# A change to a kernel

A Trainium2 kernel in Tile for eight cores. Each change is traced through the code before it is run; then its result is given, and at the end why.

## The inputs

From the reference program:

~~~python
kernel_name = 'mk_vit_tower_postln_d1_tok_img256_r4_00addf'
~~~

The reference program's inputs, by name, type and shape, before any split over the cores:

~~~text
x: bfloat16 [4, 64, 128, 64]
L0_tok_W: bfloat16 [64, 1152]
L0_attn_Wq: bfloat16 [64, 64]
L0_attn_bq: bfloat16 [64]
L0_attn_Wk: bfloat16 [64, 64]
L0_attn_bk: bfloat16 [64]
L0_attn_Wv: bfloat16 [64, 64]
L0_attn_bv: bfloat16 [64]
L0_attn_Wo: bfloat16 [64, 64]
L0_attn_bo: bfloat16 [64]
L0_ffn_sW1: bfloat16 [64, 64]
L0_ffn_sb1: bfloat16 [64]
L0_ffn_sW2: bfloat16 [64, 128]
L0_ffn_sb2: bfloat16 [128]
L0_ffn_sW3: bfloat16 [128, 64]
L0_ffn_sb3: bfloat16 [64]
L0_ffn_eW1: bfloat16 [4, 64, 128]
L0_ffn_eb1: bfloat16 [4, 128]
L0_ffn_eW2: bfloat16 [4, 128, 64]
L0_ffn_eb2: bfloat16 [4, 64]
L0_ffn_eW3: bfloat16 [4, 64, 64]
L0_ffn_eb3: bfloat16 [4, 64]
L0_ffn_gW: bfloat16 [64, 4]
L0_ffn_gb: bfloat16 [4]
~~~

## The kernel

This version passes the check below.

~~~python
import numpy as np
import ml_dtypes
import concourse.bass as bass
from concourse import mybir
F32 = mybir.dt.float32
BF = mybir.dt.bfloat16
I32 = mybir.dt.int32
AF = mybir.ActivationFunctionType
OP = mybir.AluOpType
AX = mybir.AxisListType
ET = mybir.EngineType
GROUPS = [list(range(8))]
SAFE = float((4 * 36) ** 2)
NC = 1184
def input_shard_spec():
    return {"x": (("core_a", "core_b"), None, None, "hbm")}
def _consts():
    c = np.zeros((128, NC), np.float32)
    c[:, 0:128] = np.eye(128)
    for q in range(2):
        r = slice(64 * q, 64 * q + 64)
        cen = np.eye(64) - 1.0 / 64
        c[r, 128 + 64 * q : 192 + 64 * q] = 1.0 / 64
        c[r, 256:320] = cen
        c[r, 320 + 64 * q : 384 + 64 * q] = cen
    f = np.arange(9)[:, None]
    l = np.arange(16)[None, :]
    ang = 2 * np.pi * f * l / 16
    d = np.concatenate([np.cos(ang), -np.sin(ang)], 0) / 4
    for g in range(2):
        c[32 * g : 32 * g + 18, 448:464] = d
    for h in range(4):
        for e in range(16):
            c[16 * h + e, 464 + 32 * h + e] = 1
            c[32 * h + e, 736 + h] = 1
        c[32 * h + 16 : 32 * h + 18, 740] = 1
        c[32 * h : 32 * h + 32, 741 + h % 2] = 1
    c[0:64, 592:656] = np.eye(64)
    c[0:64, 656:720] = np.eye(64)
    t = np.where(np.arange(4)[None, :] < np.arange(4)[:, None], -1e-37, 0.0)
    t[np.arange(4), np.arange(4)] = 3e38
    c[:, 720:736] = t.reshape(1, 16)
    return c.astype(ml_dtypes.bfloat16)
def kernel(tc, ins, outs):
    nc = tc.nc
    out = outs[0]
    x = ins["x"]
    g_ = lambda n: ins["L0_" + n][(slice(None),) * len(ins["L0_" + n].shape)]
    cdram = nc.inline_tensor(_consts(), name="vt_consts")
    with (
        tc.sbuf_pool(name="sb", bufs=1) as sb,
        tc.sbuf_pool(name="wk", bufs=2) as wk,
        tc.sbuf_pool(name="pt", bufs=3) as ptp,
        tc.psum_pool(name="psS", bufs=2) as psS,
        tc.psum_pool(name="psA", bufs=2) as psA,
        tc.psum_pool(name="psM", bufs=2) as psM,
        nc.allow_non_contiguous_dma(reason="small weight layouts"),
        nc.allow_low_precision(reason="bf16 operands"),
        tc.manual_schedule(engines={ET.PE, ET.Activation, ET.DVE}),
    ):
        mm = nc.tensor.matmul
        nc.scalar.preload_act_table_set("natural_log_exp_and_others")
        Wt = sb.tile([128, 32, 64], BF, name="Wt")
        wr = g_("tok_W").rearrange("(g o) (r c) -> g r o c", g=2, c=64)
        dft = sb.tile([128, 16], BF, name="dft")
        xt = sb.tile([128, 72, 32], BF, name="xt")
        cst = sb.tile([128, NC], BF, name="cst")
        wq = sb.tile([64, 3, 64], BF, name="wq")
        bcol = sb.tile([64, 4], BF, name="bcol")
        col = lambda nm: g_(nm).rearrange("(c u) -> c u", u=1)
        nc.sync.dma_start(out=Wt[0:18], in_=wr[0])
        nc.scalar.dma_start(out=Wt[32:50], in_=wr[1])
        nc.sync.dma_start(out=dft[:], in_=cdram[:, 448:464])
        nc.gpsimd.dma_start(out=cst[:, 464:743], in_=cdram[:, 464:743])
        for g in range(2):
            nc.sync.dma_start(out=xt[64 * g : 64 * g + 64, 0:64, :], in_=x[0, :, 64 * g : 64 * g + 64, :])
        nc.gpsimd.dma_start(out=bcol[:, 0:1], in_=col("attn_bq"))
        nc.gpsimd.dma_start(out=bcol[:, 1:2], in_=col("attn_bk"))
        for k, nm in enumerate(("attn_Wq", "attn_Wk", "attn_Wv")):
            nc.sync.dma_start(out=wq[:, k], in_=g_(nm)[:, :])
        bvb = sb.tile([128, 64], BF, name="bvb")
        nc.gpsimd.dma_start(out=bvb[:], in_=g_("attn_bv").partition_broadcast(128))
        nc.gpsimd.dma_start(out=bcol[:, 2:3], in_=col("attn_bo"))
        nc.sync.dma_start(out=cst[:, 0:448], in_=cdram[:, 0:448])
        warm = sb.tile([128, 512], BF, name="warm")
        nc.vector.memset(warm[:], 0.0)
        ident = cst[:, 0:128]
        VAR = cst[:, 128:256]
        CEN = cst[:, 256:320]
        CENB = cst[:, 320:448]
        EH = cst[0:64, 464:592]
        E2 = cst[0:64, 592:720]
        EYE = cst[0:64, 592:656]
        TIE = cst[:, 720:736]
        SEL = cst[:, 736:740]
        eps = sb.tile([128, 1], F32, name="eps")
        nc.vector.memset(eps[:], 1e-5)
        ones1 = sb.tile([1, 128], BF, name="ones1")
        nc.vector.memset(ones1[:], 1.0)
        pid = nc.vector.partition_id()
        pair, other = pid // 2, (pid + 1) % 2
        wo = sb.tile([64, 4, 32], BF, name="wo")
        nc.gpsimd.memset(wo[:], 0.0)
        V = [sb.tile([128, 2, 2, 4, 32], BF, name=f"V{s}") for s in range(2)]
        for s in range(2):
            nc.gpsimd.memset(V[s][:], 1.0)
        nc.sync.dma_start(out=wo[:, :, 0:16], in_=g_("attn_Wo").rearrange("o (h d) -> o h d", h=4))
        gW = sb.tile([128, 2, 2, 4], BF, name="gW")
        eW1 = sb.tile([128, 2, 4, 128], BF, name="eW1")
        sW1 = sb.tile([128, 2, 64], BF, name="sW1")
        sW2 = sb.tile([128, 2, 128], BF, name="sW2")
        W3 = sb.tile([128, 5, 64], BF, name="W3")
        gb = sb.tile([1, 2, 2, 4], BF, name="gb")
        b1r = sb.tile([4, 128], BF, name="b1r")
        b2r = sb.tile([2, 128], BF, name="b2r")
        sb2r = sb.tile([1, 128], BF, name="sb2r")
        b3 = sb.tile([1, 6, 64], BF, name="b3")
        eW2 = sb.tile([128, 4, 64], BF, name="eW2")
        for t in (W3, gW, eW1, sW1, sW2):
            nc.gpsimd.memset(t[:], 0.0)
        lo, hi = slice(0, 64), slice(64, 128)
        for e in range(2):
            nc.sync.dma_start(
                out=W3[64 * e : 64 * e + 64, e:4:2, :], in_=g_("ffn_eW3").rearrange("(p e) h o -> e h p o", p=2)[e]
            )
        nc.sync.dma_start(out=W3[:, 4, :], in_=g_("ffn_sW3")[:, :])
        nc.sync.dma_start(out=b3[:, 0:4, :], in_=g_("ffn_eb3").rearrange("(u e) o -> u e o", u=1))
        nc.sync.dma_start(out=b3[:, 4, :], in_=g_("ffn_sb3").rearrange("(u e) -> u e", u=1))
        nc.sync.dma_start(out=gW[lo, 0, 0, :], in_=g_("ffn_gW")[:, :])
        nc.sync.dma_start(out=gb[:, 0, 0, :], in_=g_("ffn_gb").rearrange("(u e) -> u e", u=1))
        nc.sync.dma_start(out=eW1[lo, 0], in_=g_("ffn_eW1").rearrange("e f h -> f e h"))
        nc.sync.dma_start(out=sW1[lo, 0, :], in_=g_("ffn_sW1")[:, :])
        nc.sync.dma_start(out=bcol[:, 3:4], in_=col("ffn_sb1"))
        nc.sync.dma_start(out=b1r[:], in_=g_("ffn_eb1"))
        nc.sync.dma_start(out=b2r[:], in_=g_("ffn_eb2").rearrange("(p e) h -> p (e h)", p=2))
        nc.sync.dma_start(out=sb2r[:], in_=g_("ffn_sb2").rearrange("(u e) -> u e", u=1))
        nc.sync.dma_start(out=eW2[:], in_=g_("ffn_eW2").rearrange("e h g -> h e g"))
        nc.sync.dma_start(out=sW2[lo, 0, :], in_=g_("ffn_sW2")[:, :])
        nc.gpsimd.tensor_copy(b3[:, 5], b3[:, 4])
        nc.gpsimd.tensor_copy(gW[hi, 0, 1], gW[lo, 0, 0])
        nc.gpsimd.tensor_scalar(gW[:, 1], gW[:, 0], -1.0, None, OP.mult)
        nc.gpsimd.tensor_copy(gb[:, 0, 1], gb[:, 0, 0])
        nc.gpsimd.tensor_scalar(gb[:, 1], gb[:, 0], -1.0, None, OP.mult)
        nc.gpsimd.tensor_copy(eW1[hi, 1], eW1[lo, 0])
        nc.gpsimd.tensor_copy(sW1[hi, 1], sW1[lo, 0])
        nc.gpsimd.tensor_copy(sW2[hi, 1], sW2[lo, 0])
        pwarm = psS.tile([128, 2, 512], F32, name="S")
        for _ in range(9):
            mm(pwarm[:, 0], lhsT=warm[:, 0:128], rhs=warm[:], start=True, stop=True)
        Weff = sb.tile([128, 16, 64], BF, name="Weff")
        pw = [psM.tile([128, 512], F32, name="m") for g in range(2)]
        for oo in range(32):
            for d in range(2):
                for g in range(2):
                    mm(
                        pw[g][64 * d : 64 * d + 64, oo * 16 : oo * 16 + 16],
                        lhsT=Wt[32 * g : 32 * g + 18, oo, :],
                        rhs=dft[32 * g : 32 * g + 18, :],
                        start=True,
                        stop=True,
                    )
        nc.vector.tensor_copy(xt[0:64, 64:72, :], xt[64:128, 0:8, :])
        nc.vector.tensor_copy(xt[64:128, 64:72, :], xt[64:128, 63:64, :].to_broadcast([64, 8, 32]))
        wv_out = Weff[:].rearrange("p l (g o) -> p g o l", g=2)
        nc.vector.tensor_copy(wv_out[:, 0], pw[0][:].rearrange("p (o l) -> p o l", l=16))
        nc.scalar.copy(wv_out[:, 1], pw[1][:].rearrange("p (o l) -> p o l", l=16))
        pT = psS.tile([128, 2, 512], F32, name="S")
        for q in range(2):
            r = slice(64 * q, 64 * q + 64)
            mm(pT[r, 0, 0:128], lhsT=wq[:, 0], rhs=EH, start=True, stop=True)
            mm(pT[r, 0, 128:256], lhsT=wq[:, 1], rhs=EH, start=True, stop=True)
            mm(pT[r, 0, 256:320], lhsT=wq[:, 2], rhs=EYE, start=True, stop=True)
        WT = sb.tile([128, 384], BF, name="WT")
        nc.scalar.copy(WT[:, 0:320], pT[:, 0, 0:320])
        bqk = sb.tile([128, 7], F32, name="bqk")
        WqT, WkT, WvT, WoT = WT[:, 0:128], WT[:, 128:256], WT[:, 256:320], WT[:, 320:384]
        mm(pT[:, 0, 384:385], lhsT=EH, rhs=bcol[:, 0:1], start=True, stop=True)
        mm(pT[:, 0, 385:386], lhsT=EH, rhs=bcol[:, 1:2], start=True, stop=True)
        mm(pT[:, 0, 386:387], lhsT=E2, rhs=bcol[:, 2:3], start=True, stop=True)
        ph = [psA.tile([128, 512], F32, name="acc") for g in range(2)]
        for l in range(16):
            for q in range(2):
                for g in range(2):
                    t0 = l + 8 * q
                    mm(
                        ph[g][64 * q : 64 * q + 64, 0:128],
                        lhsT=Weff[64 * g : 64 * g + 64, l, :],
                        rhs=xt[64 * g : 64 * g + 64, t0 : t0 + 49 : 16, :],
                        start=l == 0,
                        stop=l == 15,
                    )
        nc.vector.tensor_copy(bqk[:, 0:3], pT[:, 0, 384:387])
        nc.vector.tensor_copy(bqk[:, 5:7], cst[:, 741:743])
        nc.vector.tensor_tensor(bqk[:, 3:5], bqk[:, 5:7], bqk[:, 0:1].to_broadcast([128, 2]), OP.mult)
        nc.vector.tensor_tensor(bqk[:, 1:2], bqk[:, 1:2], cst[:, 740:741], OP.add)
        hc = sb.tile([128, 32, 2, 4], BF, name="hc")
        hr = sb.tile([128, 32, 2, 4], BF, name="hr")
        for g in range(2):
            src = ph[g][:, 0:128].rearrange("p (m v) -> p m v", m=4)
            nc.vector.tensor_scalar(hc[:, :, g].rearrange("p v m -> p m v"), src, 1e4, -1e4, OP.min, OP.max)
            nc.scalar.activation(hr[:, :, g].rearrange("p v m -> p m v"), src, AF.Identity, bias=bqk[:, 2:3])
        hcf = hc[:].rearrange("p v g m -> p (v g m)")
        hrf = hr[:].rearrange("p v g m -> p (v g m)")
        hall = sb.tile([128, 8, 256], BF, name="hall")
        with tc.collective(replica_groups=GROUPS, shared_outs=[hall[:]], sems=1) as cc:
            (recv,) = cc.sems
            inc = cc.remote_dma_broadcast_einops(hall[:], hcf, remote_sem=recv, repeat="R p f -> S p R f")
            cc.wait_inc(recv, inc, acquire=[hall[:]])
        QT = sb.tile([128, 2, 2, 2, 128], BF, name="QT")
        KT = [sb.tile([128, 2, 2, 128], BF, name=f"KT{s}") for s in range(2)]
        def project(w, h, tile_view):
            for q in range(2):
                mm(tile_view(q), lhsT=w[64 * q : 64 * q + 64, :], rhs=h[64 * q : 64 * q + 64, :], start=True, stop=True)
        pq = psS.tile([128, 2, 512], F32, name="S")
        pk = [psM.tile([128, 256], F32, name="m") for q in range(2)]
        project(WqT, hcf, lambda q: pq[:, q, 0:256])
        project(WkT, hcf, lambda q: pk[q][:])
        def evac_q(eng, b, i):
            c = slice(128 * b, 128 * b + 128)
            if eng is nc.scalar:
                nc.scalar.activation(
                    QT[:, i, b], pq[:, :, c], AF.Identity, bias=bqk[:, 3 + i : 4 + i], scale=bqk[:, 5 + i : 6 + i]
                )
            else:
                nc.vector.tensor_scalar(
                    QT[:, i, b], pq[:, :, c], bqk[:, 5 + i : 6 + i], bqk[:, 3 + i : 4 + i], OP.mult, OP.add
                )
        def evac_k(s, q, src):
            nc.vector.tensor_scalar(
                KT[s][:, :, q, :], src.rearrange("p (b t) -> p b t", b=2), bqk[:, 1:2], None, OP.add
            )
        evac_q(nc.scalar, 0, 0)
        evac_k(0, 0, pk[0][:])
        evac_q(nc.vector, 0, 1)
        def project_v(s, h):
            pv = [psM.tile([128, 2, 64], F32, name="m") for q in range(2)]
            for b in range(2):
                for q in range(2):
                    r = slice(64 * q, 64 * q + 64)
                    mm(pv[q][:, b], lhsT=h[r, b * 128 : b * 128 + 128], rhs=WvT[r, :], start=True, stop=True)
            for q in range(2):
                nc.vector.tensor_tensor(
                    V[s][:, q, :, :, 0:16],
                    pv[q][:].rearrange("p b (h d) -> p b h d", h=4),
                    bvb[:].rearrange("p (h d) -> p h d", h=4).unsqueeze(1).to_broadcast([128, 2, 4, 16]),
                    OP.add,
                )
        def scores(S, b, s, q, kb, i):
            for j in range(2):
                r = slice(64 * j, 64 * j + 64)
                mm(
                    S[:, j, i * 256 : i * 256 + 256],
                    lhsT=KT[s][r, kb, q, :],
                    rhs=QT[r, i, b].rearrange("p q t -> p (q t)"),
                    start=True,
                    stop=True,
                )
        def av(acc, P, s, q, kb, heads, first, last):
            for h in heads:
                mm(
                    acc[32 * h : 32 * h + 32, 0:256],
                    lhsT=V[s][:, q, kb, h, :],
                    rhs=P[:, h // 2, (h % 2) * 256 : (h % 2) * 256 + 256],
                    start=first,
                    stop=last,
                )
        TILES = [(s, q, kb) for s in range(2) for q in range(2) for kb in range(2)]
        def new_s(b, t):
            S = psS.tile([128, 2, 512], F32, name="S")
            scores(S, b, *TILES[t], 0)
            return S
        def do_exp(S, between=None):
            P = ptp.tile([128, 2, 512], BF, name="P")
            for c in (slice(0, 256), slice(256, 512)) if between else (slice(0, 512),):
                nc.scalar.activation(P[:, :, c], S[:, :, c], AF.Exp, scale=0.25)
                if between:
                    between.pop(0)()
            return P
        U = [sb.tile([128, 8, 32], BF, name=f"U{b}") for b in range(2)]
        for b in range(2):
            nc.gpsimd.memset(U[b][:], 0.0)
        flat = out.rearrange("b t o -> (b t o)").rearrange("(r b p f) -> b p r f", r=8, b=2, p=64)
        class Tail:
            def __init__(self, b, A):
                self.b, self.A, self.last = b, A, b == 1
                self.h1 = [wk.tile([128, 2, 256], BF, name=f"h1{p}") for p in range(2)]
                self.h2 = [wk.tile([128, 256], BF, name=f"h2{p}") for p in range(2)]
                self.m1, self.m2, self.m3 = {}, {}, {}
                self.prod = [wk.tile([128, 4, 64], BF, name=f"prod{q}") for q in range(2)]
            def small(self, name, shape=(128, 2, 4)):
                t = wk.tile(list(shape), F32, name=name)
                setattr(self, name, t)
                return t
            def norm(self, fill=None):
                b, A = self.b, self.A
                fill = fill or [lambda: None] * 4
                T = wk.tile([128, 8, 32], F32, name="T")
                nc.vector.transpose(T[:].rearrange("p k r -> p (k r)"), A[:, 0:256])
                fill[0]()
                rec = wk.tile([128, 8], F32, name="rec")
                nc.vector.reciprocal(rec[:], T[:, :, 16])
                fill[1]()
                nc.vector.tensor_tensor(
                    U[b][:, :, 0:16], T[:, :, 0:16], rec[:].unsqueeze(2).to_broadcast([128, 8, 16]), OP.mult
                )
                fill[2]()
                self.aT = wk.tile([128, 256], BF, name="aT")
                nc.vector.transpose(self.aT[:], U[b][:].rearrange("p k r -> p (k r)"))
                fill[3]()
            def z(self):
                A, b = self.A, self.b
                for q in range(2):
                    r = slice(64 * q, 64 * q + 64)
                    mm(A[r, 256:384], lhsT=CEN[r, :], rhs=hrf[r, b * 128 : b * 128 + 128], start=True, stop=False)
                for q in range(2):
                    r = slice(64 * q, 64 * q + 64)
                    mm(A[r, 256:384], lhsT=WoT, rhs=self.aT[:, q * 128 : q * 128 + 128], start=False, stop=True)
                self.zs = wk.tile([128, 128], BF, name="zs")
                nc.vector.tensor_copy(self.zs[:], A[:, 256:384])
                self.sq = wk.tile([128, 128], BF, name="sq")
                nc.vector.tensor_tensor(self.sq[:], self.zs[:], self.zs[:], OP.mult)
            def var(self):
                mm(self.A[:, 384:512], lhsT=VAR, rhs=self.sq[:], start=True, stop=True)
            def ln(self):
                nc.scalar.activation(self.small("lnv", (128, 128))[:], self.A[:, 384:512], AF.Ln, bias=eps[:])
            def rs1(self):
                rstd = wk.tile([128, 128], BF, name="rstd")
                nc.scalar.activation(rstd[:], self.lnv[:], AF.Exp, scale=-0.5)
                self.yT = wk.tile([128, 128], BF, name="yT")
                nc.vector.tensor_tensor(self.yT[:], self.zs[:], rstd[:], OP.mult)
            def logits(self):
                lg = self.A[:, 0:16]
                mm(lg, lhsT=ones1[:], rhs=gb[:].rearrange("p s q e -> p (s q e)"), start=True, stop=False)
                mm(lg, lhsT=self.yT[:], rhs=gW[:].rearrange("p s q e -> p (s q e)"), start=False, stop=True)
            def l1(self, k):
                p, e = k // 2, k % 2
                if e == 0:
                    self.m1[p] = (
                        psS.tile([128, 2, 512], F32, name="S") if self.last else psM.tile([128, 2, 256], F32, name="m")
                    )
                for q in range(2):
                    mm(
                        self.m1[p][:, e, 128 * q : 128 * q + 128],
                        lhsT=eW1[:, q, k, :],
                        rhs=self.yT[:],
                        start=True,
                        stop=True,
                    )
            def ls1(self):
                self.s1 = self.m1[0][:, 1, 256:384] if self.last else self.A[:, 128:256]
                mm(self.s1, lhsT=sW1[:].rearrange("p q h -> p (q h)"), rhs=self.yT[:], start=True, stop=True)
            def relu(self, eng, dst, src, col):
                if eng is nc.scalar:
                    nc.scalar.activation(dst, src, AF.Relu, bias=b12[:, col : col + 1])
                else:
                    nc.vector.tensor_scalar(dst, src, b12[:, col : col + 1], 0.0, OP.add, OP.max)
            def e1(self, eng, k):
                self.relu(eng, self.h1[k // 2][:, k % 2], self.m1[k // 2][:, k % 2, 0:256], k)
            def es1(self, eng):
                self.sh1 = wk.tile([128, 128], BF, name="sh1")
                self.relu(eng, self.sh1[:], self.s1, 7)
            def g1(self):
                A = self.A
                lgs, nmx = self.small("lgs"), self.small("nmx", (128, 2))
                nc.vector.tensor_copy(lgs[:], A[:, 0:8].rearrange("p (q e) -> p q e", q=2))
                nc.vector.tensor_reduce(nmx[:], A[:, 8:16].rearrange("p (q e) -> p q e", q=2), AX.X, OP.min)
                nc.vector.tensor_tensor(self.small("t1")[:], lgs[:], bc(nmx), OP.add)
            def gex(self):
                nc.scalar.activation(self.small("ex")[:], self.t1[:], AF.Exp)
            def g2(self):
                lgs = self.lgs
                dl = self.small("dl", (128, 2, 4, 4))
                nc.vector.tensor_tensor(
                    dl[:],
                    lgs[:].unsqueeze(2).to_broadcast([128, 2, 4, 4]),
                    lgs[:].unsqueeze(3).to_broadcast([128, 2, 4, 4]),
                    OP.subtract,
                )
            def g3(self):
                nc.vector.tensor_reduce(self.small("sm", (128, 2))[:], self.ex[:], AX.X, OP.add)
                bt = self.small("bt", (128, 2, 16))
                nc.vector.tensor_tensor(
                    bt[:],
                    self.dl[:].rearrange("p q a b -> p q (a b)"),
                    TIE.unsqueeze(1).to_broadcast([128, 2, 16]),
                    OP.is_gt,
                )
                nc.vector.reciprocal(self.small("rs", (128, 2))[:], self.sm[:])
                nc.vector.tensor_reduce(
                    self.small("rk")[:], bt[:].rearrange("p q (a b) -> p q a b", a=4), AX.X, OP.add
                )
                nc.vector.scalar_tensor_tensor(self.small("t2")[:], self.ex[:], -1.0, bc(self.rs), OP.add, OP.mult)
            def geu(self):
                nc.scalar.activation(self.small("eu")[:], self.t2[:], AF.Exp)
            def g4(self):
                def f0():
                    nc.vector.scalar_tensor_tensor(
                        self.small("us")[:], self.rk[:], 2.0, self.eu[:], OP.is_lt, OP.mult
                    )
                def f1():
                    nc.vector.tensor_reduce(self.small("s2", (128, 2))[:], self.us[:], AX.X, OP.add)
                def f2():
                    nc.vector.reciprocal(self.small("r2", (128, 2))[:], self.s2[:])
                def f3():
                    nc.vector.tensor_tensor(self.small("wg")[:], self.us[:], bc(self.r2), OP.mult)
                return [f0, f1, f2, f3]
            def l2(self, p):
                if self.last:
                    self.m2[p] = psS.tile([128, 2, 512], F32, name="S")[:, 0, 0:256]
                else:
                    self.m2[p] = psM.tile([128, 256], F32, name="m")[:]
                for e in range(2):
                    mm(
                        self.m2[p][64 * e : 64 * e + 64],
                        lhsT=eW2[:, 2 * p + e, :],
                        rhs=self.h1[p][:, e],
                        start=True,
                        stop=True,
                    )
            def ls2(self):
                self.ms = psM.tile([128, 256], F32, name="m")[:] if self.last else self.A[:, 0:256]
                for q in range(2):
                    mm(self.ms[:, 128 * q : 128 * q + 128], lhsT=sW2[:, q, :], rhs=self.sh1[:], start=True, stop=True)
            def e2(self, eng, p):
                self.relu(eng, self.h2[p][:], self.m2[p], 4 + p)
            def es2(self, eng):
                self.sh2 = wk.tile([128, 256], BF, name="sh2")
                self.relu(eng, self.sh2[:], self.ms, 6)
            def l3(self, q):
                t = slice(q * 128, q * 128 + 128)
                if self.last and q == 1:
                    m3 = psS.tile([128, 2, 512], F32, name="S")
                    parts = [m3[:, p, 0:128] for p in range(2)]
                    for p in range(2):
                        bias = b3c[:, 2 * p : 2 * p + 2].rearrange("p e f -> p (e f)")
                        mm(parts[p], lhsT=ones1[:], rhs=bias, start=True, stop=False)
                else:
                    m3 = psM.tile([128, 256], F32, name="m")
                    parts = [m3[:, 128 * p : 128 * p + 128] for p in range(2)]
                    mm(m3[:], lhsT=ones1[:], rhs=b3c[:, 0:4].rearrange("p e f -> p (e f)"), start=True, stop=False)
                for p in range(2):
                    mm(
                        parts[p],
                        lhsT=self.h2[p][:, t],
                        rhs=W3c[:, 2 * p : 2 * p + 2].rearrange("p e f -> p (e f)"),
                        start=False,
                        stop=p == 1 or (self.last and q == 1),
                    )
                    self.m3[q, p] = parts[p].rearrange("p (e f) -> p e f", e=2)
                self.m3[q] = None if self.last and q == 1 else m3[:].rearrange("p (e f) -> p e f", e=4)
            def gate(self, eng, q, p=None):
                es = slice(0, 4) if p is None else slice(2 * p, 2 * p + 2)
                src = self.m3[q] if p is None else self.m3[q, p]
                if eng is nc.scalar:
                    for k, e in enumerate(range(es.start, es.stop)):
                        nc.scalar.activation(self.prod[q][:, e], src[:, k], AF.Copy, scale=self.wg[:, q, e : e + 1])
                else:
                    n = es.stop - es.start
                    nc.vector.tensor_tensor(
                        self.prod[q][:, es], src, self.wg[:, q, es].unsqueeze(2).to_broadcast([128, n, 64]), OP.mult
                    )
            def z2a(self, q):
                if self.last and q == 1:
                    self.z2 = {0: self.z2[0], 1: psM.tile([128, 64], F32, name="m")[:]}
                elif q == 0:
                    self.z2 = {k: self.A[:, 256 + 64 * k : 320 + 64 * k] for k in range(2)}
                mm(self.z2[q], lhsT=ones1[:], rhs=b3c[:, 4 + q], start=True, stop=False)
                mm(self.z2[q], lhsT=self.yT[:], rhs=CENB[:, 64 * q : 64 * q + 64], start=False, stop=False)
                mm(self.z2[q], lhsT=self.sh2[:, q * 128 : q * 128 + 128], rhs=W3c[:, 4], start=False, stop=False)
            def z2p(self, q, e0=0, e1=4, stop=True):
                for e in range(e0, e1):
                    mm(self.z2[q], lhsT=ident, rhs=self.prod[q][:, e], start=False, stop=stop and e == e1 - 1)
            def fin1(self):
                ss = self.small("ss", (128, 2))
                for q in range(2):
                    junk = self.small("junk", (128, 64))
                    if self.last and q == 1:
                        zc = self.small("zc", (128, 64))
                        nc.vector.tensor_copy(zc[:], self.z2[q])
                        nc.vector.scalar_tensor_tensor(
                            junk[:], zc[:], 1.0, zc[:], OP.mult, OP.mult, accum_out=ss[:, q : q + 1]
                        )
                    else:
                        nc.scalar.activation(junk[:], self.z2[q], AF.Square, accum_out=ss[:, q : q + 1])
            def fin2(self):
                nc.scalar.activation(self.small("l2_", (128, 2))[:], self.ss[:], AF.Ln, bias=eps[:], scale=1.0 / 64)
                nc.scalar.activation(self.small("rd", (128, 2))[:], self.l2_[:], AF.Exp, scale=-0.5)
            def fin3(self):
                mine = wk.tile([128, 2, 64], BF, name="mine")
                for q in range(2):
                    if self.last and q == 1:
                        nc.vector.tensor_scalar(mine[:, q], self.zc[:], self.rd[:, q : q + 1], None, OP.mult)
                    else:
                        nc.scalar.activation(mine[:, q], self.z2[q], AF.Copy, scale=self.rd[:, q : q + 1])
                every = wk.tile([64, 8, 256], BF, name="every")
                with tc.collective(replica_groups=GROUPS, shared_outs=[every[:]], sems=1) as cc:
                    (recv,) = cc.sems
                    inc = cc.remote_dma_broadcast_einops(
                        every[:],
                        mine[:].rearrange("p q f -> p (q f)"),
                        remote_sem=recv,
                        repeat="R (p i) f -> S p R (i f)",
                        sizes={"i": 2},
                    )
                    cc.wait_inc(recv, inc, acquire=[every[:]])
                nc.sync.dma_start(out=flat[self.b], in_=every[:])
        bc = lambda t: t[:].unsqueeze(2).to_broadcast([128, 2, 4])
        acc = [psA.tile([128, 512], F32, name="acc"), None]
        def busy(b, k):
            for _ in range(k):
                mm(acc[b][:, 256:384], lhsT=warm[:, 0:128], rhs=warm[:, 0:128], start=True, stop=True)
        hooks = {}
        mid = {}
        pre_exp = {}
        between = {0: [lambda: None] * 2}
        queue = [(b, t) for b in range(2) for t in range(8)]
        S = {}
        P = {}
        def new_tile(n):
            S[n] = new_s(*queue[n])
            scores(S[n], queue[n][0], *TILES[queue[n][1]], 1)
        def run(pre):
            busy(0, 9)
            new_tile(0)
            busy(0, 13)
            for i in range(2):
                evac_q(nc.vector, 1, i)
            new_tile(1)
            pre()
            for n in range(16):
                b, t = queue[n]
                for f in pre_exp.get(n, ()):
                    f()
                P[n] = do_exp(S[n], between.get(n))
                if acc[b] is None:
                    acc[b] = psA.tile([128, 512], F32, name="acc")
                if n + 2 < 16:
                    new_tile(n + 2)
                for f in mid.get(n, ()):
                    f()
                av(acc[b], P[n], *TILES[t], range(4), t == 0, t == 7)
                if t != 7:
                    for _ in range(2):
                        mm(acc[b][0:32, 0:256], lhsT=warm[:, 0:32], rhs=warm[:, 0:256], start=False, stop=False)
                for f in hooks.get(n, ()):
                    f()
        hp = sb.tile([128, 256], BF, name="hp")
        def partner_k():
            nc.vector.tensor_copy(
                hp[:],
                hall[:]
                .rearrange("p (b s) f -> p b s f", s=2)[:, bass.ds(pair, 1), bass.ds(other, 1), :]
                .rearrange("p a b f -> p (a b f)"),
            )
            for k, v in enumerate((QT[:, 0], QT[:, 1], KT[0][:])):
                squares(k, v)
            pk1 = [psM.tile([128, 256], F32, name="m") for q in range(2)]
            project(WkT, hp[:], lambda q: pk1[q][:])
            for q in range(2):
                evac_k(1, q, pk1[q][:])
            squares(3, KT[1][:])
        sqs = [sb.tile([128, 4, 128], BF, name=f"sqs{k}") for k in range(4)]
        flag = sb.tile([1, 1], I32, name="flag")
        def squares(k, src):
            v = src.rearrange("p b q t -> p (b q) t")
            nc.vector.tensor_tensor(sqs[k][:], v, v, OP.mult)
        nrm = sb.tile([128, 2, 4], BF, name="nrm")
        mxr = sb.tile([8, 1], BF, name="mxr")
        mxs = sb.tile([1, 8], F32, name="mxs")
        pn = []
        def check1():
            pn.append(psM.tile([128, 512], F32, name="m"))
            for blk in range(4):
                for i in range(2):
                    mm(pn[0][:, 4 * blk : 4 * blk + 4], lhsT=sqs[i][:, blk], rhs=SEL, start=i == 0, stop=i == 1)
            for k in range(2):
                for blk in range(4):
                    c = 16 + 4 * (4 * k + blk)
                    mm(pn[0][:, c : c + 4], lhsT=sqs[2 + k][:, blk], rhs=SEL, start=True, stop=True)
            nc.vector.tensor_reduce(nrm[:, 0], pn[0][:, 0:16].rearrange("p (t h) -> p h t", h=4), AX.X, OP.max)
            nc.vector.tensor_reduce(nrm[:, 1], pn[0][:, 16:48].rearrange("p (t h) -> p h t", h=4), AX.X, OP.max)
        def check2():
            mm(pn[0][0:8, 64:192], lhsT=nrm[:].rearrange("p a h -> p (a h)"), rhs=ident, start=True, stop=True)
            nc.vector.tensor_reduce(mxr[:], pn[0][0:8, 64:192], AX.X, OP.max)
        def check3():
            mm(pn[0][0:1, 192:200], lhsT=mxr[:], rhs=ident[0:8, 0:8], start=True, stop=True)
            nc.vector.tensor_copy(mxs[:], pn[0][0:1, 192:200])
            pr = sb.tile([1, 4], F32, name="pr")
            prm = sb.tile([1, 1], F32, name="prm")
            nc.vector.tensor_tensor_reduce(pr[:], mxs[:, 0:4], mxs[:, 4:8], 1.0, 0.0, OP.mult, OP.max, prm[:])
            nc.vector.tensor_scalar(flag[:], prm[:], SAFE, None, OP.is_le)
        b12 = sb.tile([128, 8], F32, name="b12")
        W3c = sb.tile([128, 5, 64], BF, name="W3c")
        b3c = sb.tile([1, 6, 64], BF, name="b3c")
        def ffn_prep():
            pb = psM.tile([128, 8], F32, name="m")
            mm(pb[:, 0:4], lhsT=b1r[:], rhs=ident[0:4, 0:4], start=True, stop=True)
            mm(pb[:, 4:6], lhsT=b2r[:], rhs=ident[0:2, 0:2], start=True, stop=True)
            mm(pb[:, 6:7], lhsT=sb2r[:], rhs=ones1[:, 0:1], start=True, stop=True)
            mm(pb[:, 7:8], lhsT=E2, rhs=bcol[:, 3:4], start=True, stop=True)
            nc.vector.tensor_copy(b12[:], pb[:])
        def centre(src, dst, n, p):
            half = src[:]
            w = 64
            while w > 1:
                w //= 2
                nxt = sb.tile([p, n, w], F32, name=f"cen{n}_{w}")
                nc.gpsimd.tensor_tensor(nxt[:], half[:, :, 0:w], half[:, :, w : 2 * w], OP.add)
                half = nxt[:]
            mean = sb.tile([p, n, 1], F32, name=f"mean{n}")
            nc.gpsimd.tensor_scalar(mean[:], half, -1.0 / 64, None, OP.mult)
            nc.gpsimd.tensor_tensor(dst[:], src[:], mean[:].to_broadcast([p, n, 64]), OP.add)
        centre(W3, W3c, 5, 128)
        centre(b3, b3c, 6, 1)
        def fallback():
            for b in range(2):
                for q2 in range(2):
                    mxp = wk.tile([128, 4, 2, 2], F32, name="fmx")
                    for s in range(2):
                        for h in range(4):
                            f = psM.tile([128, 512], F32, name="m")
                            r = slice(64 * (h // 2), 64 * (h // 2) + 64)
                            mm(
                                f[:],
                                lhsT=QT[r, h % 2, b, q2, :],
                                rhs=KT[s][r].rearrange("p b q t -> p (b q t)"),
                                start=True,
                                stop=True,
                            )
                            nc.vector.tensor_reduce(mxp[:, h, s], f[:].rearrange("p (b c) -> p b c", b=2), AX.X, OP.max)
                    mx = wk.tile([128, 4], F32, name="fm")
                    nc.vector.tensor_reduce(mx[:], mxp[:].rearrange("p h s u -> p h (s u)"), AX.X, OP.max)
                    hi = wk.tile([128, 4, 32], BF, name="fhi")
                    nc.vector.memset(hi[:], 0.0)
                    nc.vector.tensor_scalar(hi[:, :, 16], mx[:], -1.0, None, OP.mult)
                    nc.vector.scalar_tensor_tensor(hi[:, :, 17], mx[:], -1.0, hi[:, :, 16], OP.mult, OP.subtract)
                    f = psM.tile([128, 128], F32, name="m")
                    mm(f[:], lhsT=hi[:].rearrange("p h e -> p (h e)"), rhs=ident, start=True, stop=True)
                    for i in range(2):
                        nc.vector.scalar_tensor_tensor(
                            QT[:, i, b, q2], f[:], bqk[:, 5 + i : 6 + i], QT[:, i, b, q2], OP.mult, OP.add
                        )
            for t, (s, q, kb) in enumerate(TILES):
                p = wk.tile([128, 2, 512], BF, name="fP") if t < 7 else P[7]
                for i in range(2):
                    for j in range(2):
                        f = psM.tile([128, 256], F32, name="m")
                        r = slice(64 * j, 64 * j + 64)
                        mm(f[:], lhsT=KT[s][r, kb, q, :], rhs=QT[r, i, 0].rearrange("p q t -> p (q t)"), start=True, stop=True)
                        nc.scalar.activation(p[:, j, i * 256 : i * 256 + 256], f[:], AF.Exp, scale=0.25)
                if t < 7:
                    av(acc[0], p, s, q, kb, range(4), t == 0, False)
            for n in (8, 9):
                for i in range(2):
                    scores(S[n], queue[n][0], *TILES[queue[n][1]], i)
        def first():
            evac_k(0, 1, pk[1][:])
            project_v(0, hcf)
            po = psM.tile([128, 64], F32, name="m")
            mm(po[:], lhsT=wo[:].rearrange("p a b -> p (a b)"), rhs=CEN[0:64, :], start=True, stop=True)
            nc.vector.tensor_copy(WoT, po[:])
        ok = []
        def load_flag():
            ok.append(nc.values_load(flag[:], engines=[ET.PE, ET.Activation, ET.DVE], min_val=0, max_val=1))
        def guard():
            with tc.If(ok[0] < 1):
                fallback()
        V_, A_ = nc.vector, nc.scalar
        hooks[0] = [partner_k]
        hooks[1] = [lambda: project_v(1, hp[:])]
        hooks[3] = [check1]
        hooks[4] = [check2]
        hooks[5] = [check3]
        hooks[6] = [ffn_prep]
        mid[7] = [load_flag, guard]
        ta = []
        def begin():
            ta.append(Tail(0, acc[0]))
            ta[0].norm()
        hooks[7] = [begin]
        hooks[9] = [lambda: ta[0].z()]
        hooks[10] = [lambda: ta[0].var()]
        pre_exp[12] = [lambda: ta[0].ln()]
        between[12] = [lambda: ta[0].rs1(), lambda: None]
        def l1_first():
            a = ta[0]
            a.logits()
            a.g1()
            for k in range(2):
                a.l1(k)
            a.e1(V_, 0)
            a.g2()
            a.e1(V_, 1)
        def l1_second():
            a = ta[0]
            for k in range(2, 4):
                a.l1(k)
            a.ls1()
            a.e1(V_, 2)
            a.e1(V_, 3)
            a.es1(V_)
        def l2_all():
            a = ta[0]
            a.l2(0)
            a.g3()
            a.l2(1)
            a.ls2()
        hooks[12] = [l1_first]
        hooks[13] = [l1_second]
        hooks[14] = [l2_all]
        pre_exp[14] = [lambda: ta[0].gex()]
        run(first)
        a, t = ta[0], Tail(1, acc[1])
        a.geu()
        t.norm(a.g4())
        a.e2(A_, 0)
        a.e2(A_, 1)
        a.es2(A_)
        a.l3(0)
        a.l3(1)
        t.z()
        a.gate(A_, 0)
        a.gate(V_, 1)
        t.var()
        a.z2a(0)
        a.z2p(0)
        a.z2a(1)
        a.z2p(1)
        t.ln()
        t.rs1()
        t.logits()
        t.l1(0)
        t.l1(2)
        t.l1(1)
        t.ls1()
        t.l1(3)
        a.fin1()
        t.g1()
        t.e1(A_, 0)
        t.gex()
        t.e1(V_, 2)
        t.e1(A_, 1)
        t.g2()
        t.e1(V_, 3)
        t.es1(A_)
        a.fin2()
        t.g3()
        t.l2(0)
        t.e2(A_, 0)
        t.l2(1)
        t.ls2()
        t.geu()
        t.e2(V_, 1)
        for f in t.g4():
            f()
        t.es2(A_)
        a.fin3()
        t.l3(0)
        t.l3(1)
        t.z2a(0)
        t.z2a(1)
        t.gate(V_, 0)
        t.gate(A_, 1, 1)
        t.gate(V_, 1, 0)
        t.z2p(0)
        t.z2p(1, 2, 4, stop=False)
        t.z2p(1, 0, 2)
        t.fin1()
        t.fin2()
        t.fin3()
~~~

## The check

Each version is built for the chip and then run in the instruction-level simulator with its race detector on. The run must end, and the outputs must be finite and agree with the reference within bounds. A version can fail by a data race, a semaphore race, a deadlock, NaN or inf, wrong values, a read of memory that it has not written, or a refusal by the build. The simulator fills memory that was never written with NaN and refuses most reads of bytes that still belong to an earlier tile. Tile gives a tile its slot at its first write; tiles of one tag take their slots in the order in which the code first writes them, while other ready work may be reordered; a deadlock over slots is found when the kernel is built. The race detector takes semaphore waits and drains, with what follows from them, as order. Queue order serves between TensorE's matmuls and transposes, except in the row-tile case below; on another engine it does not order a compute instruction's write after an earlier compute instruction's read, whatever the distance. It also counts as data races, when nothing orders them, two engines on one PSUM bank and 32-partition quadrant, reads included; two matmuls from different row tiles of one tiling mode into one bank and quadrant; and two Pool instructions in which different Q7 cores both read or both write the same 16 partitions, the cores being counted from each operand's start partition. A wait on an engine's compute instruction covers its earlier compute instructions. Most reads of SBUF or PSUM bytes last written under another tensor's name are refused, padding included.

## Change 1, to the kernel above

~~~diff
--- before.py
+++ after.py
@@ -56,7 +56,7 @@
         tc.psum_pool(name="psM", bufs=2) as psM,
         nc.allow_non_contiguous_dma(reason="small weight layouts"),
         nc.allow_low_precision(reason="bf16 operands"),
-        tc.manual_schedule(engines={ET.PE, ET.Activation, ET.DVE}),
+        tc.manual_schedule(engines={ET.PE, ET.Activation, ET.DVE, ET.Pool}),
     ):
         mm = nc.tensor.matmul
         nc.scalar.preload_act_table_set("natural_log_exp_and_others")
@@ -99,6 +99,7 @@
         nc.vector.memset(ones1[:], 1.0)
         pid = nc.vector.partition_id()
         pair, other = pid // 2, (pid + 1) % 2
+        U = [sb.tile([128, 8, 32], BF, name=f"U{b}") for b in range(2)]
         wo = sb.tile([64, 4, 32], BF, name="wo")
         nc.gpsimd.memset(wo[:], 0.0)
         V = [sb.tile([128, 2, 2, 4, 32], BF, name=f"V{s}") for s in range(2)]
@@ -116,7 +117,7 @@
         sb2r = sb.tile([1, 128], BF, name="sb2r")
         b3 = sb.tile([1, 6, 64], BF, name="b3")
         eW2 = sb.tile([128, 4, 64], BF, name="eW2")
-        for t in (W3, gW, eW1, sW1, sW2):
+        for t in (W3, gW, eW1, sW1, sW2, *U):
             nc.gpsimd.memset(t[:], 0.0)
         lo, hi = slice(0, 64), slice(64, 128)
         for e in range(2):
@@ -136,17 +137,11 @@
         nc.sync.dma_start(out=sb2r[:], in_=g_("ffn_sb2").rearrange("(u e) -> u e", u=1))
         nc.sync.dma_start(out=eW2[:], in_=g_("ffn_eW2").rearrange("e h g -> h e g"))
         nc.sync.dma_start(out=sW2[lo, 0, :], in_=g_("ffn_sW2")[:, :])
-        nc.gpsimd.tensor_copy(b3[:, 5], b3[:, 4])
-        nc.gpsimd.tensor_copy(gW[hi, 0, 1], gW[lo, 0, 0])
-        nc.gpsimd.tensor_scalar(gW[:, 1], gW[:, 0], -1.0, None, OP.mult)
-        nc.gpsimd.tensor_copy(gb[:, 0, 1], gb[:, 0, 0])
-        nc.gpsimd.tensor_scalar(gb[:, 1], gb[:, 0], -1.0, None, OP.mult)
-        nc.gpsimd.tensor_copy(eW1[hi, 1], eW1[lo, 0])
-        nc.gpsimd.tensor_copy(sW1[hi, 1], sW1[lo, 0])
-        nc.gpsimd.tensor_copy(sW2[hi, 1], sW2[lo, 0])
         pwarm = psS.tile([128, 2, 512], F32, name="S")
-        for _ in range(9):
-            mm(pwarm[:, 0], lhsT=warm[:, 0:128], rhs=warm[:], start=True, stop=True)
+        def fill(k, n=512):
+            for _ in range(k):
+                mm(pwarm[:, 0, 0:n], lhsT=warm[:, 0:128], rhs=warm[:, 0:n], start=True, stop=True)
+        fill(9)
         Weff = sb.tile([128, 16, 64], BF, name="Weff")
         pw = [psM.tile([128, 512], F32, name="m") for g in range(2)]
         for oo in range(32):
@@ -177,6 +172,7 @@
         mm(pT[:, 0, 384:385], lhsT=EH, rhs=bcol[:, 0:1], start=True, stop=True)
         mm(pT[:, 0, 385:386], lhsT=EH, rhs=bcol[:, 1:2], start=True, stop=True)
         mm(pT[:, 0, 386:387], lhsT=E2, rhs=bcol[:, 2:3], start=True, stop=True)
+        fill(4)
         ph = [psA.tile([128, 512], F32, name="acc") for g in range(2)]
         for l in range(16):
             for q in range(2):
@@ -189,6 +185,7 @@
                         start=l == 0,
                         stop=l == 15,
                     )
+        fill(3)
         nc.vector.tensor_copy(bqk[:, 0:3], pT[:, 0, 384:387])
         nc.vector.tensor_copy(bqk[:, 5:7], cst[:, 741:743])
         nc.vector.tensor_tensor(bqk[:, 3:5], bqk[:, 5:7], bqk[:, 0:1].to_broadcast([128, 2]), OP.mult)
@@ -211,7 +208,7 @@
         def project(w, h, tile_view):
             for q in range(2):
                 mm(tile_view(q), lhsT=w[64 * q : 64 * q + 64, :], rhs=h[64 * q : 64 * q + 64, :], start=True, stop=True)
-        pq = psS.tile([128, 2, 512], F32, name="S")
+        pq = psA.tile([128, 2, 256], F32, name="acc")
         pk = [psM.tile([128, 256], F32, name="m") for q in range(2)]
         project(WqT, hcf, lambda q: pq[:, q, 0:256])
         project(WkT, hcf, lambda q: pk[q][:])
@@ -231,7 +228,7 @@
             )
         evac_q(nc.scalar, 0, 0)
         evac_k(0, 0, pk[0][:])
-        evac_q(nc.vector, 0, 1)
+        evac_q(nc.scalar, 0, 1)
         def project_v(s, h):
             pv = [psM.tile([128, 2, 64], F32, name="m") for q in range(2)]
             for b in range(2):
@@ -276,9 +273,6 @@
                 if between:
                     between.pop(0)()
             return P
-        U = [sb.tile([128, 8, 32], BF, name=f"U{b}") for b in range(2)]
-        for b in range(2):
-            nc.gpsimd.memset(U[b][:], 0.0)
         flat = out.rearrange("b t o -> (b t o)").rearrange("(r b p f) -> b p r f", r=8, b=2, p=64)
         class Tail:
             def __init__(self, b, A):
@@ -506,12 +500,10 @@
                 nc.sync.dma_start(out=flat[self.b], in_=every[:])
         bc = lambda t: t[:].unsqueeze(2).to_broadcast([128, 2, 4])
         acc = [psA.tile([128, 512], F32, name="acc"), None]
-        def busy(b, k):
-            for _ in range(k):
-                mm(acc[b][:, 256:384], lhsT=warm[:, 0:128], rhs=warm[:, 0:128], start=True, stop=True)
         hooks = {}
         mid = {}
         pre_exp = {}
+        pre_new = {}
         between = {0: [lambda: None] * 2}
         queue = [(b, t) for b in range(2) for t in range(8)]
         S = {}
@@ -520,11 +512,8 @@
             S[n] = new_s(*queue[n])
             scores(S[n], queue[n][0], *TILES[queue[n][1]], 1)
         def run(pre):
-            busy(0, 9)
+            fill(5, 128)
             new_tile(0)
-            busy(0, 13)
-            for i in range(2):
-                evac_q(nc.vector, 1, i)
             new_tile(1)
             pre()
             for n in range(16):
@@ -534,6 +523,8 @@
                 P[n] = do_exp(S[n], between.get(n))
                 if acc[b] is None:
                     acc[b] = psA.tile([128, 512], F32, name="acc")
+                for f in pre_new.get(n, ()):
+                    f()
                 if n + 2 < 16:
                     new_tile(n + 2)
                 for f in mid.get(n, ()):
@@ -610,7 +601,15 @@
             mean = sb.tile([p, n, 1], F32, name=f"mean{n}")
             nc.gpsimd.tensor_scalar(mean[:], half, -1.0 / 64, None, OP.mult)
             nc.gpsimd.tensor_tensor(dst[:], src[:], mean[:].to_broadcast([p, n, 64]), OP.add)
+        nc.gpsimd.tensor_copy(gW[hi, 0, 1], gW[lo, 0, 0])
+        nc.gpsimd.tensor_scalar(gW[:, 1], gW[:, 0], -1.0, None, OP.mult)
+        nc.gpsimd.tensor_copy(gb[:, 0, 1], gb[:, 0, 0])
+        nc.gpsimd.tensor_scalar(gb[:, 1], gb[:, 0], -1.0, None, OP.mult)
+        nc.gpsimd.tensor_copy(eW1[hi, 1], eW1[lo, 0])
+        nc.gpsimd.tensor_copy(sW1[hi, 1], sW1[lo, 0])
+        nc.gpsimd.tensor_copy(sW2[hi, 1], sW2[lo, 0])
         centre(W3, W3c, 5, 128)
+        nc.gpsimd.tensor_copy(b3[:, 5], b3[:, 4])
         centre(b3, b3c, 6, 1)
         def fallback():
             for b in range(2):
@@ -650,12 +649,13 @@
                         nc.scalar.activation(p[:, j, i * 256 : i * 256 + 256], f[:], AF.Exp, scale=0.25)
                 if t < 7:
                     av(acc[0], p, s, q, kb, range(4), t == 0, False)
-            for n in (8, 9):
-                for i in range(2):
-                    scores(S[n], queue[n][0], *TILES[queue[n][1]], i)
+            for i in range(2):
+                scores(S[8], queue[8][0], *TILES[queue[8][1]], i)
         def first():
             evac_k(0, 1, pk[1][:])
             project_v(0, hcf)
+            for i in range(2):
+                evac_q(nc.vector, 1, i)
             po = psM.tile([128, 64], F32, name="m")
             mm(po[:], lhsT=wo[:].rearrange("p a b -> p (a b)"), rhs=CEN[0:64, :], start=True, stop=True)
             nc.vector.tensor_copy(WoT, po[:])
@@ -672,7 +672,8 @@
         hooks[4] = [check2]
         hooks[5] = [check3]
         hooks[6] = [ffn_prep]
-        mid[7] = [load_flag, guard]
+        pre_exp[7] = [load_flag]
+        pre_new[7] = [guard]
         ta = []
         def begin():
             ta.append(Tail(0, acc[0]))
~~~

### Trace

1. Hunks in order.
 - `manual_schedule` gains `ET.Pool`: Pool runs in written order.
 - `U` is created earlier; its memsets join the `W3, gW, ...` loop.
 - The eight Pool copies move from after the weight DMAs to around `centre`.
 - `fill(k, n)` replaces the warm loop and writes `pwarm[:, 0, 0:n]` (psS, tag "S"). It is called with 9, 4 and 3, then (5, 128) in `run`.
 - `pq` moves from psS `[128, 2, 512]` tag "S" to psA `[128, 2, 256]` tag "acc".
 - `evac_q(0, 1)` goes from Vector to Scalar.
 - `busy` is removed; `pre_new` hooks are added before `new_tile(n + 2)`.
 - `evac_q(nc.vector, 1, i)` moves into `first`, after `project_v(0, hcf)`.
 - `fallback` recomputes only `S[8]`.
 - `load_flag` moves to `pre_exp[7]`, `guard` to `pre_new[7]`.

2. Pool order. Are sources ready for `nc.gpsimd.tensor_copy(gW[hi, 0, 1], gW[lo, 0, 0])` in its new place? The memset of `gW` and the Sync DMA into `gW[lo, 0, 0]` both stand earlier in the text, so the tracked dependency holds. `b3[:, 5]` is copied from `b3[:, 4]` after `centre(W3, ...)` and before `centre(b3, b3c, 6, 1)`, which reads all six rows. `W3c`, `b3c` are first read in `l3`, later in the text. The Pool queue in written order holds memsets and DMA issues, the broadcast of `hall`, the copies and `centre`, then the broadcasts of `fin3`; none waits for something a later Pool instruction produces. Closed.

3. `U`. It is written by the memset loop over all of `[128, 8, 32]`, then columns 0:16 by `norm`, then read by the transpose. The columns 16:32 stay zero, under the same name. Closed by `for t in (..., *U)`.

4. Tag "S", two slots of 4 KiB (two banks each). First writes: `pwarm` slot 0 by `fill(9)`, `pT` slot 1, then `S[0]`, `S[1]`. With `pq` gone from the tag, `S[0]` can take the slot of `pT`, whose last reader is `nc.vector.tensor_copy(bqk[:, 0:3], ...)`, long before. `S[1]` can take the slot of `pwarm`, whose last access is `fill(5, 128)`, written before `new_tile(0)` on the same PE queue. No cycle. `pwarm` is never read, and all its matmuls are full K=128.

5. Tag "acc", two slots of one bank. First writes: `ph[0]` slot 0, `ph[1]` slot 1, `pq` third, `acc[0]` fourth, `acc[1]` fifth. `pq` waits for the `hc` and `hr` readers of a `ph`; those precede it. `acc[0]` is now first written by `av` at n=0. `acc[1]` at n=8 needs `pq` free: its last reads are `evac_q(nc.vector, 1, i)` in `first`, before the loop. `pq` is 2·256·4 = 2048 bytes, exactly one bank, so space is fine. No deadlock over slots.

6. The `pq` layout itself. The writes are `project(WqT, hcf, lambda q: pq[:, q, 0:256])`, with `lhsT=w[64 * q : 64 * q + 64, :]`, `rhs=h[64 * q : 64 * q + 64, :]`.
 - q=0: K on partitions 0:64, so row tile 0; output partitions 0:128, bytes 0:1024 of the bank.
 - q=1: K on partitions 64:128, so row tile 64; output partitions 0:128, bytes 1024:2048 of the same bank.
 Before, the q stride was 512 fp32 = 2048 bytes, so q=0 and q=1 lay in different banks. Now both lie in one bank and in all four quadrants.

7. Does anything order those two? Both read `WqT` and `hcf`, are issued consecutively on PE, and write disjoint columns, so there is no data dependency; nor is there an intervening semaphore on the first matmul's completion. The page "PSUM — Partial Sum Buffer" of the Trainium skill states that different row tiles may not access one PSUM bank at the same time, that software must keep them apart, and that two such writes in one bank and quadrant raise the collision error. Tile leaves these two TensorE instructions in queue order only, which does not suffice across row tiles of one tiling mode in one bank and quadrant. The tiling mode is the same for both (64 rows by 128 columns). The disjoint columns do not help, as the unit is bank and quadrant.

8. Could an existing pattern show this is tolerated? Neighbours all separate the row tiles: `pk[q]`, `pv[q]`, `pw[g]`, `ph[g]` are separate tiles, and `scores` writes `S[:, j, ...]` with j a whole 2048-byte bank apart. In `z`, the row tiles `CEN[r, :]` write `A[r, 256:384]`, different quadrants. Only the new `pq` puts two row tiles into one bank and quadrant. The suspicion stands: a data race.

9. Evacuation. `evac_q` reads `pq[:, :, c]` with c up to 256, inside the new shape. `evac_q(nc.scalar, 0, 1)` uses `bias=bqk[:, 4:5]`, `scale=bqk[:, 6:7]`, legal per-partition operands written earlier. Scalar and Vector both read the `pq` bank (b=0 on Scalar, b=1 on Vector); Tile serializes two engines on a bank within a tensor. Closed.

10. `QT` for b=1: written in `first`, after `new_tile(1)`. Its first score use is `new_tile(8)` at n=6; `squares` reads it in `hooks[0]`. Both are later. Closed.

11. The guard. `flag` is written by `check3` in `hooks[5]`, loaded at `pre_exp[7]`. At `pre_new[7]`, `P[7]` is written and `S[8]` exists, created at n=6; `S[9]` is not yet made. `fallback` updates `QT`, refills `P[7]`, accumulates tiles 0 to 6 into `acc[0]` with `t == 0` restarting, and rescores `S[8]`. `new_tile(9)` then uses the updated `QT`. Consistent with dropping 9 from the list.

12. Weighing. Pool order, slots, `U` and the guard trace through cleanly. The `pq` pair is met at the first projection, on every schedule, since PE runs in written order with nothing between. The forecast is a data race between the two row-tile matmuls into the `pq` bank.

Verdict before the run: it fails with a data race (chance of passing: 4 in 100).

### Result

The version failed with a data race.

~~~text
concourse.bass_interp.WorkerRaceCondition: Worker process crashed during simulation: 1 (exit code 1), 2 (exit code 1), 3 (exit code 1), 4 (exit code 1), 5 (exit code 1), 6 (exit code 1), 7 (exit code 1), 8 (exit code 1)
Worker 1 raised bass_rust.PsumBankConflict: PSUM bank conflict (core 0): PE WRITE(acc_436) and the earlier PE WRITE(acc_436) both use PSUM bank 4, partitions 0-31, and nothing orders them: the earlier instruction is PE instruction #436 and engine PE is only synchronized with PE instructions through #428. PSUM collision: two Tensor Engine matmuls from different row tiles (stationary operands at SBUF partitions 0 and 64, tiling mode 64x128) write the same PSUM bank quadrant (partitions 0-127 and 0-127) without ordering. The PE array runs different row tiles of one tiling mode concurrently; on tr [cut]
Prior Instruction I-439 :  PE Matmult wait:S[Activation_88]>=3 out=[dt.float32@acc_436_set:[[512, 128], [1, 256]]] in=[dt.bfloat16@hc_421_set:[[256, 64], [1, 256]], dt.bfloat16@WT_338_set:[[384, 64], [1, 128]]] start_tensor_calc=True stop_tensor_calc=True tile_size=(64, 128) tile_position=(0, 0) ldweights=False  layer=timed_kernel
Current Instruction I-440 :  PE Matmult out=[dt.float32@acc_436_set+256:[[512, 128], [1, 256]]] in=[dt.bfloat16@hc_421_set+16384:[[256, 64], [1, 256]], dt.bfloat16@WT_338_set+24576:[[384, 64], [1, 128]]] start_tensor_calc=True stop_tensor_calc=True tile_size=(64, 128) tile_position=(64, 0) ldweights=False  update:S[PE_88]+=5 layer=timed_kernel
Prior Instruction Traceback:
File "kernel.py", line 213, in kernel
project(WqT, hcf, lambda q: pq[:, q, 0:256])
File "kernel.py", line 210, in project
mm(tile_view(q), lhsT=w[64 * q : 64 * q + 64, :], rhs=h[64 * q : 64 * q + 64, :], start=True, stop=True)
~~~

## Trying a fix

Steps 6 and 7 found it: I-439 and I-440 are the two `project` matmuls of `pq`, at positions (0, 0) and (64, 0), both in `acc_436`, bank 4, offsets 0 and 256. Each q needs its own bank.

~~~diff
--- before.py
+++ after.py
@@ -209,18 +209,19 @@
             for q in range(2):
                 mm(tile_view(q), lhsT=w[64 * q : 64 * q + 64, :], rhs=h[64 * q : 64 * q + 64, :], start=True, stop=True)
-        pq = psA.tile([128, 2, 256], F32, name="acc")
+        pq = [psA.tile([128, 256], F32, name="acc") for q in range(2)]
         pk = [psM.tile([128, 256], F32, name="m") for q in range(2)]
-        project(WqT, hcf, lambda q: pq[:, q, 0:256])
+        project(WqT, hcf, lambda q: pq[q][:])
         project(WkT, hcf, lambda q: pk[q][:])
         def evac_q(eng, b, i):
             c = slice(128 * b, 128 * b + 128)
-            if eng is nc.scalar:
-                nc.scalar.activation(
-                    QT[:, i, b], pq[:, :, c], AF.Identity, bias=bqk[:, 3 + i : 4 + i], scale=bqk[:, 5 + i : 6 + i]
-                )
-            else:
-                nc.vector.tensor_scalar(
-                    QT[:, i, b], pq[:, :, c], bqk[:, 5 + i : 6 + i], bqk[:, 3 + i : 4 + i], OP.mult, OP.add
-                )
+            for q in range(2):
+                if eng is nc.scalar:
+                    nc.scalar.activation(
+                        QT[:, i, b, q], pq[q][:, c], AF.Identity, bias=bqk[:, 3 + i : 4 + i], scale=bqk[:, 5 + i : 6 + i]
+                    )
+                else:
+                    nc.vector.tensor_scalar(
+                        QT[:, i, b, q], pq[q][:, c], bqk[:, 5 + i : 6 + i], bqk[:, 3 + i : 4 + i], OP.mult, OP.add
+                    )
         def evac_k(s, q, src):
             nc.vector.tensor_scalar(
~~~

Two live "acc" tiles occupy two banks, so the row tiles no longer meet. They take the slots of `ph[0]` and `ph[1]`, read before `hcf` exists; `acc[0]` and `acc[1]` need them only after `first` has evacuated b=1. PSUM stays at eight banks, and each split evacuation writes the same `QT` values. The remaining risk is a fault that the early stop hid, above all in the reordered Pool copies or the moved guard. Chance of passing: 84 in 100.

The patched version passed the check.

The run confirms that a bank per row tile cures the fault, with `pq` kept in psA; the patched version was not run on a chip. It gives up one slot of slack: `acc[0]` now waits for the b=1 evacuations of `pq[0]`, and `evac_q` issues four more instructions. "read before `hcf` exists" is false for `hr`, whose Scalar reads `hcf` does not need; the slot release orders them.

## Why change 1 failed

The deciding rule is in the message and in the Trainium skill's PSUM page: matmuls from different row tiles of one tiling mode must not write one bank and quadrant unordered.

In the passing kernel `pq` was `[128, 2, 512]`, a stride of 2048 bytes, so q=0 and q=1 had a bank each.

The fault counts on a chip too: the page reports error 1004 for such pairs at four or more fp32 columns, and here there are 256. This kernel was not run on one.

The trace in hindsight. The forecast was right, and steps 6 and 7, which decided it, hold. The result settles step 7's question whether anything orders the two matmuls: the second has no wait.

The failing version's build finished, so it found no deadlock over slots (steps 4 and 5). Its run stopped at this pair and left the closings of steps 2, 3 and 9 to 11 open.

The patched version keeps the hunks of steps 2, 3, 10 and 11 and passes with them together. For step 9 it bears on the split evacuation only. Nothing printed shows that the arm with `fallback` was taken, so step 11's account of what it recomputes rests on the code.

To carry over. When a PSUM tile is shrunk or moved to another pool, recompute the byte stride between the parts written by matmuls whose operands start at different partitions, and check that row tiles of one tiling mode still have separate 2 KiB banks or separate quadrants, or that a wait on the first matmul's completion or an explicit drain orders the second.
